# Moving the attention feature map (ELU + 1) from ScalarE and GpSimd onto VectorE, with the qkv PSUM bank and qk hand-offs re-synchronised

A Trainium2 kernel in raw Bass, reviewed for correctness before it was run.

## The reference

~~~python
import numpy as np
import jax
import jax.numpy as jnp
def _softmax(x, axis=-1):
    return jax.nn.softmax(x, axis=axis)
def _gelu(x):
    return jax.nn.gelu(x, approximate=True)
def _silu(x):
    return jax.nn.silu(x)
def _sigmoid(x):
    return jax.nn.sigmoid(x)
def _layernorm(x, axis=-1, eps=1e-05):
    m = jnp.mean(x, axis=axis, keepdims=True)
    v = jnp.var(x, axis=axis, keepdims=True)
    return (x - m) / jnp.sqrt(v + eps)
def _scatter_add(tgt, idx, src, axis=0):
    return tgt.at[idx].add(src)
def _segment_sum(src, seg, n):
    return jax.ops.segment_sum(src, seg, n)
kernel_name = 'mk_macaron_d1_jaxref_r8_f735e7'
def setup_inputs(seed: int=0):
    np.random.seed(seed)
    _w = jnp.asarray
    def _L0_attn_setup():
        import jax, jax.numpy as jnp
        import numpy as np
        D_MODEL = 128
        N_HEADS = 16
        D_HEAD = D_MODEL // N_HEADS
        EPS = 1e-06
        B, N = (1, 256)
        def _phi(x):
            return jax.nn.elu(x) + 1.0
        def _split_heads(y, b, n):
            return y.reshape(b, n, N_HEADS, D_HEAD).transpose(0, 2, 1, 3)
        key = jax.random.key(seed)
        ks = jax.random.split(key, 10)
        s = 1.0 / np.sqrt(D_MODEL)
        return {'x': jax.random.normal(ks[0], (B, N, D_MODEL), dtype=jnp.float32), 'mask': jnp.tril(jnp.ones((N, N), dtype=bool)), 'Wq': jax.random.normal(ks[1], (D_MODEL, D_MODEL), dtype=jnp.float32) * s, 'bq': jax.random.normal(ks[2], (D_MODEL,), dtype=jnp.float32) * s, 'Wk': jax.random.normal(ks[3], (D_MODEL, D_MODEL), dtype=jnp.float32) * s, 'bk': jax.random.normal(ks[4], (D_MODEL,), dtype=jnp.float32) * s, 'Wv': jax.random.normal(ks[5], (D_MODEL, D_MODEL), dtype=jnp.float32) * s, 'bv': jax.random.normal(ks[6], (D_MODEL,), dtype=jnp.float32) * s, 'Wo': jax.random.normal(ks[7], (D_MODEL, D_MODEL), dtype=jnp.float32) * s, 'bo': jax.random.normal(ks[8], (D_MODEL,), dtype=jnp.float32) * s}
    _L0_attn_in = _L0_attn_setup()
    def _L0_ffn_setup():
        import jax, jax.numpy as jnp
        import numpy as np
        NUM_EXPERTS = 8
        TOP_K = 2
        B, S, D, DF = (4, 256, 128, 512)
        key = jax.random.key(seed)
        ks = jax.random.split(key, 5)
        scale_in = 1.0 / np.sqrt(D)
        scale_ff = 1.0 / np.sqrt(DF)
        return {'x': jax.random.normal(ks[0], (B, S, D), dtype=jnp.float32), 'Wg': jax.random.normal(ks[1], (D, NUM_EXPERTS), dtype=jnp.float32) * scale_in, 'W1': jax.random.normal(ks[2], (NUM_EXPERTS, D, DF), dtype=jnp.float32) * scale_in, 'b1': jnp.zeros((NUM_EXPERTS, DF), dtype=jnp.float32), 'W2': jax.random.normal(ks[3], (NUM_EXPERTS, DF, D), dtype=jnp.float32) * scale_ff, 'b2': jnp.zeros((NUM_EXPERTS, D), dtype=jnp.float32)}
    _L0_ffn_in = _L0_ffn_setup()
    _d = {'L0_attn_x': _L0_attn_in['x'], 'L0_attn_mask': _L0_attn_in['mask'], 'L0_attn_Wq': _L0_attn_in['Wq'], 'L0_attn_bq': _L0_attn_in['bq'], 'L0_attn_Wk': _L0_attn_in['Wk'], 'L0_attn_bk': _L0_attn_in['bk'], 'L0_attn_Wv': _L0_attn_in['Wv'], 'L0_attn_bv': _L0_attn_in['bv'], 'L0_attn_Wo': _L0_attn_in['Wo'], 'L0_attn_bo': _L0_attn_in['bo'], 'L0_ffn_Wg': _L0_ffn_in['Wg'], 'L0_ffn_W1': _L0_ffn_in['W1'], 'L0_ffn_b1': _L0_ffn_in['b1'], 'L0_ffn_W2': _L0_ffn_in['W2'], 'L0_ffn_b2': _L0_ffn_in['b2']}
    _x0 = _d['L0_attn_x']
    _d['L0_attn_x'] = jax.random.normal(jax.random.fold_in(jax.random.key(seed), 1), (1, 2048, 128), dtype=_x0.dtype)
    del _x0
    return _d
def reference(L0_attn_x, L0_attn_mask, L0_attn_Wq, L0_attn_bq, L0_attn_Wk, L0_attn_bk, L0_attn_Wv, L0_attn_bv, L0_attn_Wo, L0_attn_bo, L0_ffn_Wg, L0_ffn_W1, L0_ffn_b1, L0_ffn_W2, L0_ffn_b2):
    def _L0_attn_ref(x, mask, Wq, bq, Wk, bk, Wv, bv, Wo, bo):
        import jax, jax.numpy as jnp
        import numpy as np
        D_MODEL = 128
        N_HEADS = 16
        D_HEAD = D_MODEL // N_HEADS
        EPS = 1e-06
        B, N = (1, 256)
        def _phi(x):
            return jax.nn.elu(x) + 1.0
        def _split_heads(y, b, n):
            return y.reshape(b, n, N_HEADS, D_HEAD).transpose(0, 2, 1, 3)
        b, n, _ = x.shape
        q = _phi(_split_heads(x @ Wq.T + bq, b, n))
        k = _phi(_split_heads(x @ Wk.T + bk, b, n))
        v = _split_heads(x @ Wv.T + bv, b, n)
        kv = jnp.einsum('bhnd,bhne->bhnde', k, v)
        kv_prefix = jnp.cumsum(kv, axis=2)
        k_prefix = jnp.cumsum(k, axis=2)
        numer = jnp.einsum('bhnd,bhnde->bhne', q, kv_prefix)
        denom = jnp.einsum('bhnd,bhnd->bhn', q, k_prefix)[..., None]
        out_heads = numer / (denom + EPS)
        merged = out_heads.transpose(0, 2, 1, 3).reshape(b, n, D_MODEL)
        return merged @ Wo.T + bo
    def _L0_ffn_ref(x, Wg, W1, b1, W2, b2):
        import jax, jax.numpy as jnp
        import numpy as np
        NUM_EXPERTS = 8
        TOP_K = 2
        B, S, D, DF = (4, 256, 128, 512)
        gate_logits = jnp.einsum('bsd,de->bse', x, Wg)
        top_w, top_i = jax.lax.top_k(gate_logits, TOP_K)
        top_w = jax.nn.softmax(top_w.astype(jnp.float32), axis=-1).astype(x.dtype)
        onehot = jax.nn.one_hot(top_i, NUM_EXPERTS, dtype=x.dtype)
        w_per_expert = jnp.einsum('bske,bsk->bse', onehot, top_w)
        results = jnp.zeros_like(x)
        for i in range(NUM_EXPERTS):
            h = jax.nn.gelu(jnp.einsum('bsd,df->bsf', x, W1[i]) + b1[i])
            out_i = jnp.einsum('bsf,fd->bsd', h, W2[i]) + b2[i]
            results = results + w_per_expert[..., i:i + 1] * out_i
        return results
    x = L0_attn_x
    x = x + 0.5 * _L0_ffn_ref(_layernorm(x, axis=-1), L0_ffn_Wg, L0_ffn_W1, L0_ffn_b1, L0_ffn_W2, L0_ffn_b2)
    x = x + _L0_attn_ref(_layernorm(x, axis=-1), L0_attn_mask, L0_attn_Wq, L0_attn_bq, L0_attn_Wk, L0_attn_bk, L0_attn_Wv, L0_attn_bv, L0_attn_Wo, L0_attn_bo)
    x = x + 0.5 * _L0_ffn_ref(_layernorm(x, axis=-1), L0_ffn_Wg, L0_ffn_W1, L0_ffn_b1, L0_ffn_W2, L0_ffn_b2)
    return x
_drawn_inputs = setup_inputs
def setup_inputs(seed=0):
    import zlib
    import numpy as np
    out = dict(_drawn_inputs(seed))
    spreads = {'L0_ffn_b1': (0.0, 0.1), 'L0_ffn_b2': (0.0, 0.1)}
    factors = {'L0_attn_bq': 22.089, 'L0_attn_bk': 26.072, 'L0_attn_Wq': 3.116}
    for name, (base, spread) in spreads.items():
        noise = np.random.default_rng([zlib.crc32(name.encode()), seed]).standard_normal(out[name].shape)
        drawn = base * np.exp(spread * noise) if base else spread * noise
        out[name] = jnp.asarray(drawn.astype(out[name].dtype))
    for name, factor in factors.items():
        out[name] = (out[name] * factor).astype(out[name].dtype)
    return out
~~~

## The kernel before

This version passed the check below.

Parts that the change does not touch are left out, as marked.

~~~python
from contextlib import ExitStack
import concourse.bass as bass
from concourse import mybir
F32 = mybir.dt.float32
F32R = mybir.dt.float32r
BF16 = mybir.dt.bfloat16
I32 = mybir.dt.int32
U32 = mybir.dt.uint32
ALU = mybir.AluOpType
ACT = mybir.ActivationFunctionType
AX = mybir.AxisListType
P = 128
RING = 3
def at_least(eng, sem, value):
    if isinstance(value, int) and value <= 0:
        return
    eng.wait_ge(sem, value)
def macaron_kernel(nc, x_d, Wa, ba, Wg, W1b, W2, b2, out_d):
    T, D = x_d.shape[1], x_d.shape[2]
    E, DF = W2.shape[0], W2.shape[1]
    H, DH = 16, D // 16
    NT = T // P
    FC = DF // P
    TOPK = 2
    NS = (TOPK * T + E * (P - 1)) // P
    QD = 3 * D
    VE = DH + 1
    LN_EPS, ATT_EPS = 1e-5, 1e-6
    CH = 4
    WARM_COUNTS, WARM_HOTS, WARM_INVERSE, WARM_EXPERTS, WARM_ATTENTION, WARM_PROJECT = 8, 4, 4, 8, 9, 4
    NC = NT // CH
    KT = TOPK * NT
    HOTS = ((0, 8), (8, 16), (16, 20))
    ACT_Q, POOL_Q = 20, 30
    assert D == P and NS % RING == 0 and T & (T - 1) == 0
    with ExitStack() as ctx:
        def sb(name, shape, dt=F32):
            return ctx.enter_context(nc.sbuf_tensor(name, shape, dt))
        def sem(name):
            return ctx.enter_context(nc.semaphore(name))
        banks = ctx.enter_context(nc.psum_tensor("banks", [P, 8, 512], F32))
# ... lines 42 to 137 left out
        neg = sb("neg", [P, 2, 2 * P])
        expo = sb("expo", [P, 2, 2 * P])
        qk = sb("qk", [P, 2, 2 * P])
        vx = sb("vx", [P, 2, VE, H])
        qT = sb("qT", [P, 2, P])
# ... lines 143 to 151 left out
        xn_rows = [nc.dram_tensor(f"xn_rows{f}", [T, D], F32).ap() for f in range(2)]
        y_rows = [nc.dram_tensor(f"y_rows{f}", [TOPK * T + NS * P, D], F32).ap() for f in range(2)]
        x_in = [sem(f"x_in{c}") for c in range(NC)]
        wg_in, w2_in, b2_in, attn_in = map(sem, ("wg_in", "w2_in", "b2_in", "attn_in"))
        w1b_in = [sem(f"w1b_in{r}") for r in range(RING)]
        experts_ready, expert_w_ready = sem("experts_ready"), sem("expert_w_ready")
        b2_blk_ready, w_all_ready, w_allT_ps, w_allT_sb = map(
            sem, ("b2_blk_ready", "w_all_ready", "w_allT_ps", "w_allT_sb"))
        b2_ps, b2_added, x_mid = sem("b2_ps"), sem("b2_added"), sem("x_mid")
        const_step, consts, blank_ready = sem("const_step"), sem("consts"), sem("blank_ready")
        center_ready, fold_ps, fold_sb, bo_added = map(sem, ("center_ready", "fold_ps", "fold_sb", "bo_added"))
        shift_step = sem("shift_step")
        dve_step = sem("dve_step")
        var_ready, std_ready, shift_ready = sem("var_ready"), sem("std_ready"), sem("shift_ready")
        xn_ready, xn_stored = sem("xn_ready"), sem("xn_stored")
        xnT_ps, xnT_sb, logits_ps = sem("xnT_ps"), sem("xnT_sb"), sem("logits_ps")
        chosen_ready, counts_ps, before_ps = sem("chosen_ready"), sem("counts_ps"), sem("before_ps")
        stats_ready = sem("stats_ready")
        att_var, att_rstd, ln3_root, ln3_step, ln3_ready = map(
            sem, ("att_var", "att_rstd", "ln3_root", "ln3_step", "ln3_ready"))
        hi_ready, pair_ready = sem("hi_ready"), sem("pair_ready")
        x_first, inter_ps = sem("x_first"), sem("inter_ps")
        hot_ready, back_ps, table_ready = sem("hot_ready"), sem("back_ps"), sem("table_ready")
        lo_ready, off_ready, act_hot_ready = sem("lo_ready"), sem("off_ready"), sem("act_hot_ready")
        gap_ready, gap_exp_ready = sem("gap_ready"), sem("gap_exp_ready")
        gathered = [sem(f"gathered{r}") for r in range(RING)]
        scattered = [sem(f"scattered{r}") for r in range(RING)]
        xg_ps, xg_sb, h_ps, h_biased, h_gelu = map(sem, ("xg_ps", "xg_sb", "h_ps", "h_biased", "h_gelu"))
        y_ps, y_sb = map(sem, ("y_ps", "y_sb"))
        y_loaded = [[sem(f"y_loaded{k}_{c}") for c in range(NC)] for k in range(TOPK)]
        xa_sb, xa_ps, xaT_sb, qkv_ps = map(sem, ("xa_sb", "xa_ps", "xaT_sb", "qkv_ps"))
        neg_sb, exp_sb, v_sb, phi_sb, relu_sb = map(sem, ("neg_sb", "exp_sb", "v_sb", "phi_sb", "relu_sb"))
        qT_ps, qT_sb, kv_sb, prefix_ps = map(sem, ("qT_ps", "qT_sb", "kv_sb", "prefix_ps"))
        state_ps, state_sb = map(sem, ("state_ps", "state_sb"))
        prod_sb, local_sb, nd_sb, den_sb, rden_sb = map(sem, ("prod_sb", "local_sb", "nd_sb", "den_sb", "rden_sb"))
        merged_sb, m_ps, mT_sb, proj_ps, x_attn = map(sem, ("merged_sb", "m_ps", "mT_sb", "proj_ps", "x_attn"))
        x_final, out_stored = sem("x_final"), sem("out_stored")
        spare_ready = sem("spare_ready")
        xg_bank = banks[:, 0, 0:P]
        def y_bank(r): return banks[:, 5 + r, 0:P]
        def h_bank(r): return banks[:, 2 + r, :]
        w_allT_bank = banks[:, 1, 0:P]
        def xnT_bank(c): return banks[:, 2 + c, :]
        PARTS = (((0, NT // 2), (NT // 2, NT)), ((0, NT - 2), (NT - 2, NT)))
        def logit_bank(f, k):
            bank, first = (((6, 0), (0, 0)), ((3, H * VE), (0, 0)))[f][k]
            return banks[:, bank, first:first + NT * E]
        def parts_done(f, k):
            return len(PARTS[0]) * f + k + 1
        before_bank = banks[:, 7, 0:NT * E]
        count_bank = banks[:, 1, 0:E]
        back_bank = banks[:, 0, 0:2 * NS]
        prefix_bank = banks[:, 0:3, 0:VE // 3 * P]
        qkv_bank = banks[:, 4, 0:QD]
        xa_bank, qT_bank, xn_bank = banks[:, 5, 0:P], banks[:, 5, P:2 * P], banks[:, 4, QD:QD + P]
        def xn_tail_bank(t): return banks[:, (1, 2, 4, 5)[t % 4], 0:P]
# ... lines 208 to 264 left out
        def _(pool):
# ... lines 266 to 270 left out
            g.memset(head_mask[:, :, :], 1.0).then_inc(const_step, 1)
            pool.wait_ge(const_step, 5)
            g.affine_select(out=ident[:, :], in_=ident[:, :], compare_op=ALU.not_equal, fill=1.0, base=0,
                            pattern=[[-1, P]], channel_multiplier=1).then_inc(consts, 1)
# ... lines 275 to 288 left out
            g.affine_select(out=head_mask[:, :, :], in_=head_mask[:, :, :], compare_op=ALU.is_ge, fill=0.0, base=0,
                            pattern=[[0, VE], [-DH, H]], channel_multiplier=1).then_inc(const_step, 1)
            pool.wait_ge(const_step, 6)
            g.affine_select(out=head_mask[:, :, :], in_=head_mask[:, :, :], compare_op=ALU.is_ge, fill=0.0,
                            base=DH - 1, pattern=[[0, VE], [DH, H]], channel_multiplier=-1).then_inc(consts, 1)
            g.memset(tile_mask[:, :], 1.0).then_inc(const_step, 1)
            pool.wait_ge(const_step, 7)
            g.affine_select(out=tile_mask[:, :], in_=tile_mask[:, :], compare_op=ALU.is_ge, fill=0.0, base=0,
                            pattern=[[-E, NT]], channel_multiplier=1).then_inc(const_step, 1)
            pool.wait_ge(const_step, 8)
            g.affine_select(out=tile_mask[:, :], in_=tile_mask[:, :], compare_op=ALU.is_ge, fill=0.0, base=E - 1,
                            pattern=[[E, NT]], channel_multiplier=-1).then_inc(const_step, 1)
# ... lines 301 to 306 left out
            g.memset(center[:, :], -1.0 / D).then_inc(const_step, 1)
            pool.wait_ge(const_step, 15)
            g.affine_select(out=center[:, :], in_=center[:, :], compare_op=ALU.not_equal, fill=1.0 - 1.0 / D, base=0,
                            pattern=[[-1, P]], channel_multiplier=1).then_inc(center_ready, 1)
            g.memset(vx[:, :, :, :], 1.0).then_inc(consts, 1)
            g.memset(state[:, :], 0.0).then_inc(consts, 1)
            pool.wait_ge(b2_in, 16 * NT)
            g.tensor_tensor(b2_blk[:, :, :], b2_rep[:, :].unsqueeze(1).to_broadcast([P, NT, P]),
                            tile_mask[:, :].unsqueeze(2).to_broadcast([P, NT, P]), ALU.mult).then_inc(b2_blk_ready, 1)
            def ffn_moves(f):
                for a in range(0, KT, KT // 4):
                    pool.wait_ge(hi_ready, 2 * f + 2 * a // KT + 1)
                    b = a + KT // 4
                    g.tensor_tensor(hi_val[:, a:b, 1, :], hi_hot[:, a:b, :],
                                    pair_no[:, a:b].unsqueeze(2).to_broadcast([P, KT // 4, NS]), ALU.mult).then_inc(pair_ready, 1)
                for q in range(POOL_Q, KT):
                    g.tensor_scalar(lo_hot[:, q, :], lane_no[:, :], lo_f[:, q:q + 1], None,
                                    ALU.is_equal).then_inc(pair_ready, 1)
                pool.wait_ge(xn_stored, 16 * (NC + NT * f))
                pool.wait_ge(table_ready, f + 1)
                lag = 7
                for n in range(NS + lag):
                    if n < NS:
                        at_least(pool, xg_ps, NS * f + n - RING + 1)
                        g.indirect_dma_start(
                            out=xg[:, n % RING, :], out_offset=None, in_=xn_rows[f][:, :],
                            in_offset=bass.IndirectOffsetOnAxis(ap=src_row[:, n:n + 1], axis=0),
                        ).then_inc(gathered[n % RING], 16)
                    i = n - lag
                    if i >= 0:
                        pool.wait_ge(y_sb, NS * f + i + 1)
                        g.indirect_dma_start(
                            out=y_rows[f][:, :],
                            out_offset=bass.IndirectOffsetOnAxis(ap=dst_row[:, i:i + 1], axis=0),
                            in_=y_tile[:, i % RING, :], in_offset=None,
                        ).then_inc(scattered[i % RING], 16)
            def reciprocal_root(k, a, b):
                pool.wait_ge(att_var, k + 1)
                g.tensor_tensor(rstd[:, a:b], var[:, a:b], minus_half[:, a:b], ALU.pow).then_inc(att_rstd, 1)
            ffn_moves(0)
            reciprocal_root(0, 0, CH)
            def outer(i):
                r = i % 2
                pool.wait_ge(relu_sb, i + 1)
                pool.wait_ge(exp_sb, i + 1)
                g.tensor_tensor(qk[:, r, :], qk[:, r, :], expo[:, r, :], ALU.add).then_inc(phi_sb, 1)
                pool.wait_ge(phi_sb, i + 1)
                pool.wait_ge(v_sb, i + 1)
                at_least(pool, prefix_ps, i - 1)
                k4 = qk[:, r, P:2 * P].rearrange("p (h d) -> p h d", h=H).unsqueeze(1).to_broadcast([P, DH, H, DH])
                v4 = vx[:, r, 0:DH, :].unsqueeze(3).to_broadcast([P, DH, H, DH])
                o4 = kv[:, r, :, :].rearrange("p e (h d) -> p e h d", h=H)
                g.tensor_tensor(o4, k4, v4, ALU.mult).then_inc(kv_sb, 1)
            def ln3_moments(b):
                t = b * CH
                pool.wait_ge(stats_ready, NT + t + CH)
                at_least(pool, ln3_ready, b)
                st = stats[:, t:t + CH, :]
                g.tensor_tensor(halves_3[:, :, :], st[:, :, 1:3], st[:, :, 4:6], ALU.add).then_inc(ln3_step, 1)
                g.tensor_tensor(apart_3[:, :], st[:, :, 1], st[:, :, 4], ALU.subtract).then_inc(ln3_step, 1)
                pool.wait_ge(ln3_step, b * 7 + 2)
                g.tensor_tensor(halves_3[:, :, :], halves_3[:, :, :], halves_scale[:, :, :], ALU.mult).then_inc(ln3_step, 1)
                g.tensor_tensor(apart_quarter_3[:, :], apart_3[:, :], quarter[:, :], ALU.mult).then_inc(ln3_step, 1)
                pool.wait_ge(ln3_step, b * 7 + 4)
                g.tensor_tensor(apart_3[:, :], apart_3[:, :], apart_quarter_3[:, :], ALU.mult).then_inc(ln3_step, 1)
                g.tensor_tensor(var_3[:, :], halves_3[:, :, 1], eps[:, :], ALU.add).then_inc(ln3_step, 1)
                pool.wait_ge(ln3_step, b * 7 + 6)
                g.tensor_tensor(var_3[:, :], var_3[:, :], apart_3[:, :], ALU.add).then_inc(ln3_step, 1)
                pool.wait_ge(ln3_step, b * 7 + 7)
                g.tensor_tensor(rstd_3[:, t:t + CH], var_3[:, :], minus_half[:, 0:CH], ALU.pow).then_inc(ln3_root, 1)
                pool.wait_ge(ln3_root, b + 1)
                g.tensor_tensor(shift_3[:, t:t + CH], halves_3[:, :, 0], rstd_3[:, t:t + CH], ALU.mult).then_inc(ln3_ready, 1)
            def add_bo(j):
                pool.wait_ge(xa_sb, 2 * j + 2)
                x2 = x[:, 2 * j:2 * j + 2, :]
                g.tensor_tensor(x2, x2, w_fold[:, QD:].unsqueeze(1).to_broadcast([P, 2, P]), ALU.add).then_inc(bo_added, 1)
            for i in range(NT):
                outer(i)
                if i == 0:
                    reciprocal_root(1, CH, NT)
                    pool.wait_ge(fold_sb, 2)
                if i % 2 == 0:
                    add_bo(i // 2)
                if i >= CH + 2 and i % CH == 2:
                    ln3_moments(i // CH - 1)
            ln3_moments(NC - 1)
            ffn_moves(1)
        @block.scalar
        def _(act):
            s = nc.scalar
            def ffn(f):
# ... lines 398 to 414 left out
                act.wait_ge(off_ready, f + 1)
                s.activation(lo_hot[:, ACT_Q:POOL_Q, :], off[:, :, :], ACT.Relu, scale=-1.0,
                             bias=tri[:, P - 1:P]).then_inc(act_hot_ready, 1)
                s.activation(warm[:, f, 0:1], tri[:, 0:1], ACT.Exp)
# ... lines 419 to 454 left out
                s.copy(xnT[:, (t % 2) * P:(t % 2 + 1) * P], bank).then_inc(xnT_sb, 1)
            def norm(i):
                if i == CH:
                    act.wait_ge(shift_ready, 2)
                at_least(act, xa_ps, i - 1)
                s.activation(xa[:, i % 2, :], x[:, i, :], ACT.Identity,
                             bias=shift[:, i:i + 1], scale=rstd[:, i:i + 1]).then_inc(xa_sb, 1)
            def pre(i):
                r = i % 2
                act.wait_ge(xa_ps, i + 1)
                at_least(act, qkv_ps, i - 1)
                s.copy(xaT[:, r, :], xa_bank).then_inc(xaT_sb, 1)
                act.wait_ge(qkv_ps, i + 1)
                at_least(act, exp_sb, i - 1)
                s.activation(neg[:, r, :], qkv_bank[:, 0:2 * P], ACT.Relu, scale=-1.0).then_inc(neg_sb, 1)
                at_least(act, kv_sb, i - 1)
                at_least(act, state_ps, i - 1)
                s.copy(vx[:, r, 0:DH, :], qkv_bank[:, 2 * P:QD].rearrange("p (h d) -> p d h", h=H)).then_inc(v_sb, 1)
                at_least(act, prod_sb, i - 1)
                s.activation(qk[:, r, :], qkv_bank[:, 0:2 * P], ACT.Relu).then_inc(relu_sb, 1)
                act.wait_ge(neg_sb, i + 1)
                at_least(act, phi_sb, i - 1)
                s.activation(expo[:, r, :], neg[:, r, :], ACT.Exp, scale=-1.0).then_inc(exp_sb, 1)
                if i >= 4:
                    turned_3(i - 4, xn_bank)
            def post(i):
                act.wait_ge(m_ps, i + 1)
                at_least(act, proj_ps, i - 1)
                s.copy(mT[:, i % 2, :], m_bank).then_inc(mT_sb, 1)
            act.wait_ge(consts, 14)
            act.wait_ge(shift_ready, 1)
            norm(0)
            norm(1)
            pre(0)
            pre(1)
            norm(2)
            NORM_LAG = 2 * CH
            for i in range(NT):
# ... lines 493 to 512 left out
        def _(dve):
# ... lines 514 to 519 left out
            def variance(a, b, done):
                me, mo = stats[:, a:b, 1], stats[:, a:b, 4]
                v.tensor_tensor(m_sum[:, a:b], me, mo, ALU.add).then_inc(dve_step, 1)
                v.tensor_tensor(v_sum[:, a:b], stats[:, a:b, 2], stats[:, a:b, 5], ALU.add).then_inc(dve_step, 1)
                steps[0] += 2
                link(v.tensor_tensor(m_dif[:, a:b], me, mo, ALU.subtract))
# ... lines 526 to 529 left out
                link(v.scalar_tensor_tensor(out=v_dif[:, a:b], in0=v_sum[:, a:b], scalar=1.0 / D, in1=v_dif[:, a:b],
                                            op0=ALU.mult, op1=ALU.add))
                v.tensor_scalar(var[:, a:b], v_dif[:, a:b], LN_EPS, None, ALU.add).then_inc(done, 1)
            def attention_shift(k, a, b):
                dve.wait_ge(att_rstd, k + 1)
                v.scalar_tensor_tensor(out=shift[:, a:b], in0=mean[:, a:b], scalar=-1.0, in1=rstd[:, a:b],
                                       op0=ALU.mult, op1=ALU.mult).then_inc(shift_step, 1)
                dve.wait_ge(shift_step, k + 1)
                v.tensor_scalar(shift[:, a:b], shift[:, a:b], 1.0, None, ALU.add).then_inc(shift_ready, 1)
            def gate_and_route(f):
                if f == 0:
                    dve.wait_ge(consts, 14)
                for k, (a, b) in enumerate(PARTS[f]):
# ... lines 543 to 552 left out
                    steps[0] += 2 * E - 1
                    if f == 1 and k == 0:
                        residual(NT - 1)
                        moments(NT - 1)
# ... lines 557 to 568 left out
                link(v.tensor_reduce(first_tile[:, :], below[:, :, :], AX.X, ALU.add))
                v.tensor_tensor(end_tile[:, :], first_tile[:, :], tiles_of[:, :], ALU.add).then_inc(dve_step, 1)
                steps[0] += 1
                link(v.tensor_scalar(first_tile[:, :], first_tile[:, :], float(P), None, ALU.mult))
# ... lines 573 to 577 left out
                with nc.allow_low_precision(reason="whole numbers below 2 ** 24, summed in float32"):
                    link(v.tensor_reduce(pos_i[:, :], picked[:, :, :, :].rearrange("p k t e -> p (k t) e"),
                                         AX.X, ALU.add))
                v.tensor_scalar(hi_i[:, :], pos_i[:, :], 7, None, ALU.logical_shift_right).then_inc(dve_step, 1)
                steps[0] += 1
# ... lines 583 to 599 left out
                link(v.tensor_tensor(past[:, :, :], slot_no[:, :].unsqueeze(2).to_broadcast([P, NS, E]),
                                     end_tile[:, :].unsqueeze(1).to_broadcast([P, NS, E]), ALU.is_ge))
                link(v.tensor_reduce(expert_f[:, :], past[:, :, :], AX.X, ALU.add))
                v.tensor_scalar(expert_i[:, :], expert_f[:, :], float(E - 1), None, ALU.min).then_inc(experts_ready, 1)
                dve.wait_ge(back_ps, f + 1)
# ... lines 605 to 609 left out
                link(v.scalar_tensor_tensor(out=row_f[:, :], in0=back[:, NS:2 * NS], scalar=float(P), in1=back[:, 0:NS],
                                            op0=ALU.mult, op1=ALU.add))
                link(v.scalar_tensor_tensor(out=dst_row[:, :], in0=row_f[:, :], scalar=-float(P), in1=empty[:, :],
                                            op0=ALU.add, op1=ALU.add))
                v.tensor_scalar(src_row[:, :], dst_row[:, :], T - 1, None, ALU.bitwise_and).then_inc(table_ready, 1)
                v.tensor_scalar(expert_w[:, :], expert_f[:, :], float(E - 1), float(DF), ALU.min, ALU.mult).then_inc(expert_w_ready, 1)
                both = logit[:, :, :].unsqueeze(1).to_broadcast([P, TOPK, NT, E])
                link(v.tensor_tensor(picked[:, :, :, :], is_rank[:, :, :, :], both, ALU.mult))
                link(v.tensor_reduce(top[:, :, :], picked[:, :, :, :], AX.X, ALU.add))
                if f == 0:
                    v.tensor_tensor(gap[:, :], top[:, 1, :], top[:, 0, :], ALU.subtract).then_inc(gap_ready, 1)
# ... lines 621 to 624 left out
                dve.wait_ge(gap_exp_ready, f + 1)
                link(v.tensor_scalar(gap_den[:, :], gap_exp[:, :], 1.0, 2.0, ALU.add, ALU.mult))
                link(v.reciprocal(half_w[:, 0, :], gap_den[:, :]))
                link(v.tensor_tensor(half_w[:, 1, :], half_w[:, 0, :], gap_exp[:, :], ALU.mult))
                link(v.tensor_tensor(w_pair[:, :, :, :], is_rank[:, :, :, :],
                                     half_w[:, :, :].unsqueeze(3).to_broadcast([P, TOPK, NT, E]), ALU.mult))
                v.tensor_tensor(w_all[:, :, :], w_pair[:, 0, :, :], w_pair[:, 1, :, :], ALU.add).then_inc(w_all_ready, 1)
            def experts(f):
                base = NS * f
                def hidden(i, r):
                    dve.wait_ge(h_ps, base + i + 1)
                    at_least(dve, h_gelu, base + i - RING + 1)
                    v.tensor_tensor(h_pre[:, r, :].rearrange("p (c n) -> p c n", c=FC),
                                    h_bank(r).rearrange("p (c n) -> p c n", c=FC),
                                    w1b[:, r, DF:DF + FC].unsqueeze(2).to_broadcast([P, FC, P]),
                                    ALU.add).then_inc(h_biased, 1)
                def output(j, r):
                    i = j * RING + r
                    dve.wait_ge(y_ps, base + i + 1)
                    at_least(dve, scattered[r], j * 16 + 16 * (NS // RING) * f)
                    v.tensor_copy(y_tile[:, r, :], y_bank(r)).then_inc(y_sb, 1)
                LAG = 2
                hidden(0, 0)
                hidden(1, 1)
                hidden(2, 2)
                output(0, 0)
                with dve.Fori(1, NS // RING) as j:
                    for r in range(RING):
                        hidden(j * RING + r, r)
                        output(j if r >= LAG else j - 1, (r - LAG) % RING)
                output(NS // RING - 1, RING - 2)
                output(NS // RING - 1, RING - 1)
            def combine(f):
                for c in range(NC):
                    dve.wait_ge(b2_ps, NC * f + c + 1)
                    xc = x[:, c * CH:(c + 1) * CH, :].rearrange("p t d -> p (t d)")
                    v.tensor_tensor(xc, banks[:, 2 + c, :], xc, ALU.add).then_inc(b2_added, 1)
                for t in range(NT):
                    if t % CH == 0:
                        dve.wait_ge(y_loaded[0][t // CH], 16 * (f + 1))
                        dve.wait_ge(b2_added, NC * f + t // CH + 1)
                        for u in range(t, t + CH):
                            v.scalar_tensor_tensor(out=x[:, u, :], in0=y_back[:, 0, u, :],
                                                   scalar=half_w[:, 0, u:u + 1], in1=x[:, u, :],
                                                   op0=ALU.mult, op1=ALU.add).then_inc(x_first, 1)
                        dve.wait_ge(y_loaded[1][t // CH], 16 * (f + 1))
                    dve.wait_ge(x_first, NT * f + t + 1)
                    v.scalar_tensor_tensor(out=x[:, t, :], in0=y_back[:, 1, t, :],
                                           scalar=half_w[:, 1, t:t + 1], in1=x[:, t, :],
                                           op0=ALU.mult, op1=ALU.add).then_inc(x_final if f else x_mid, 1)
                    if f == 0 and t:
                        dve.wait_ge(x_mid, t)
                        v.bn_stats(stats[:, t - 1, :], x[:, t - 1, :]).then_inc(stats_ready, 1)
                        if t == CH:
                            dve.wait_ge(stats_ready, CH)
                            variance(0, CH, att_var)
                    if f == 0 and t == 2 * CH - 2:
                        attention_shift(0, 0, CH)
                if f == 0:
                    dve.wait_ge(x_mid, NT)
                    v.bn_stats(stats[:, NT - 1, :], x[:, NT - 1, :]).then_inc(stats_ready, 1)
                    dve.wait_ge(stats_ready, NT)
                    variance(CH, NT, att_var)
            v.memset(blank[:, :], 0.0).then_inc(blank_ready, 1)
            def start_half(half):
                a, b = half * NT // 2, (half + 1) * NT // 2
                for t in range(a, b):
                    if t % CH == 0:
                        dve.wait_ge(x_in[t // CH], 16)
                    v.bn_stats(stats[:, t, :], x[:, t, :]).then_inc(dve_step, 1)
                steps[0] += b - a
                dve.wait_ge(dve_step, steps[0])
                variance(a, b, var_ready)
                dve.wait_ge(std_ready, half + 1)
                link(v.reciprocal(rstd[:, a:b], std[:, a:b]))
# ... lines 700 to 707 left out
            def attend(i):
                r = i % 2
                dve.wait_ge(prefix_ps, i + 1)
                at_least(dve, local_sb, i)
                q4 = qk[:, r, 0:P].unsqueeze(1).unsqueeze(1).to_broadcast([P, 3, VE // 3, P])
                v.tensor_tensor(prod[:, :].rearrange("p (b e n) -> p b e n", b=3, n=P),
                                prefix_bank.rearrange("p b (e n) -> p b e n", n=P), q4, ALU.mult).then_inc(prod_sb, 1)
                dve.wait_ge(prod_sb, i + 1)
                at_least(dve, nd_sb, i)
                v.tensor_reduce(local[:, :, :].rearrange("p e h -> p (e h)"),
                                prod[:, :].rearrange("p (g d) -> p g d", d=DH), AX.X, ALU.add).then_inc(local_sb, 1)
                dve.wait_ge(local_sb, i + 1)
                dve.wait_ge(inter_ps, i + 1)
                v.tensor_tensor(nd[:, :, :].rearrange("p e h -> p (e h)"), inter_bank,
                                local[:, :, :].rearrange("p e h -> p (e h)"), ALU.add).then_inc(nd_sb, 1)
                if i:
                    residual(i - 1)
                dve.wait_ge(nd_sb, i + 1)
                v.tensor_scalar(den[:, :], nd[:, DH, :], ATT_EPS, None, ALU.add).then_inc(den_sb, 1)
                dve.wait_ge(state_ps, i + 1)
                v.tensor_tensor(state[:, :], state_bank, head_mask[:, :, :].rearrange("p e h -> p (e h)"),
                                ALU.mult).then_inc(state_sb, 1)
                dve.wait_ge(den_sb, i + 1)
                v.reciprocal(rden[:, :], den[:, :]).then_inc(rden_sb, 1)
                if i:
                    moments(i - 1)
                dve.wait_ge(rden_sb, i + 1)
                at_least(dve, m_ps, i - 1)
                v.tensor_tensor(merged[:, r, :].rearrange("p (h d) -> p d h", h=H), nd[:, 0:DH, :],
                                rden[:, :].unsqueeze(1).to_broadcast([P, DH, H]), ALU.mult).then_inc(merged_sb, 1)
                if i == 0:
                    attention_shift(1, CH, NT)
            def residual(i):
                dve.wait_ge(bo_added, i // 2 + 1)
                dve.wait_ge(proj_ps, i + 1)
                v.tensor_tensor(x[:, i, :], proj_bank, x[:, i, :], ALU.add).then_inc(x_attn, 1)
            def moments(i):
                dve.wait_ge(x_attn, i + 1)
                v.bn_stats(stats[:, i, :], x[:, i, :]).then_inc(stats_ready, 1)
            for i in range(NT):
                attend(i)
            gate_and_route(1)
            experts(1)
            combine(1)
        @block.tensor
        def _(pe):
            mm = nc.tensor.matmul
            def keep_warm(n, bank=6):
                for _ in range(n):
                    mm(banks[:, bank, :], blank[:, 0:P], blank[:, :], start=True, stop=True)
            pe.wait_ge(blank_ready, 1)
            pe.wait_ge(consts, 14)
            def gate():
                def turn(c):
                    for t in range(c * CH, (c + 1) * CH):
                        pe.wait_ge(xn_ready, t + 1)
                        last = pe.transpose(xnT_bank(c)[:, (t % CH) * P:(t % CH + 1) * P], xn[:, t, :], ident[:, :])
                    last.then_inc(xnT_ps, 1)
                def logits(c):
# ... lines 767 to 818 left out
            def experts(f):
# ... lines 820 to 850 left out
                def step(j, r, last=False):
                    i = j * RING + r
                    if not (last and r + 2 >= RING):
                        transposed_rows(j, r, 2)
                    if not (last and r + 1 >= RING):
                        hidden(j, r, 1)
                    if not (isinstance(i, int) and i == 0):
                        output(i - 1, (r - 1) % RING)
                transposed_rows(0, 0, 0)
# ... lines 860 to 881 left out
            experts(0)
            wqkv = w_fold[:, 0:QD]
            def turn_3(t, bank):
                pe.wait_ge(x_attn, t + 1)
                at_least(pe, xnT_sb, NC + t)
                pe.transpose(bank, x[:, t, :], ident[:, :]).then_inc(xnT_ps, 1)
            def gate_3(t, part=0, done=False):
                pe.wait_ge(xnT_sb, NC + t + 1)
                last = mm(logit_bank(1, part)[:, t * E:(t + 1) * E], xnT[:, (t % 2) * P:(t % 2 + 1) * P], wg_mid[:, :],
                          start=True, stop=True)
                if done:
                    last.then_inc(logits_ps, 1)
            def turn_x(i):
                pe.wait_ge(xa_sb, i + 1)
                at_least(pe, xaT_sb, i)
                at_least(pe, qT_sb, i - 1)
                pe.transpose(xa_bank, xa[:, i % 2, :], ident[:, :]).then_inc(xa_ps, 1)
            def project(i):
                at_least(pe, relu_sb, i)
                if i >= 4:
                    turn_3(i - 4, xn_bank)
                pe.wait_ge(xaT_sb, i + 1)
                mm(qkv_bank, xaT[:, i % 2, :], wqkv, start=True, stop=True).then_inc(qkv_ps, 1)
            def turn_m(i):
                pe.wait_ge(merged_sb, i + 1)
                at_least(pe, x_attn, i)
                pe.transpose(m_bank, merged[:, i % 2, :], ident[:, :]).then_inc(m_ps, 1)
            def out_proj(i):
                pe.wait_ge(mT_sb, i + 1)
                mm(proj_bank, mT[:, i % 2, :], w_attn[:, QD:], start=True, stop=True).then_inc(proj_ps, 1)
            def attn(i):
                r = i % 2
                lead = i + 2 < NT
                pe.wait_ge(phi_sb, i + 1)
                pe.wait_ge(xaT_sb, min(i + 2, NT))
                pe.transpose(qT_bank, qk[:, r, 0:P], ident[:, :]).then_inc(qT_ps, 1)
                pe.wait_ge(kv_sb, i + 1)
                at_least(pe, prod_sb, i)
                n = VE // 3
                for b in range(2):
                    mm(prefix_bank[:, b, :], tri[:, :], kv[:, r, b * n:(b + 1) * n, :].rearrange("p e n -> p (e n)"),
                       start=True, stop=True)
                mm(prefix_bank[:, 2, 0:2 * P], tri[:, :], kv[:, r, 2 * n:, :].rearrange("p e n -> p (e n)"),
                   start=True, stop=True)
                mm(prefix_bank[:, 2, 2 * P:], tri[:, :], qk[:, r, P:2 * P], start=True, stop=True).then_inc(prefix_ps, 1)
                if i:
                    turn_m(i - 1)
                if lead:
                    turn_x(i + 2)
                pe.wait_ge(qT_sb, i + 1)
                if i:
                    pe.wait_ge(state_sb, i)
                at_least(pe, nd_sb, i)
                if i >= 3:
                    gate_3(i - 3)
                mm(inter_bank, qT[:, r, :], state[:, :], start=True, stop=True).then_inc(inter_ps, 1)
                if i:
                    out_proj(i - 1)
                if lead:
                    project(i + 2)
                mm(state_bank, qk[:, r, P:2 * P], vx[:, r, :, :].rearrange("p e h -> p (e h)"),
                   start=(i == 0), stop=True, skip_group_check=True).then_inc(state_ps, 1)
                if not lead:
                    pe.wait_ge(relu_sb, NT)
                    turn_3(i - 2, xn_bank)
            pe.wait_ge(x_mid, 1)
            keep_warm(WARM_ATTENTION)
            for i in range(2):
                turn_x(i)
                project(i)
                if i == 0:
                    keep_warm(WARM_PROJECT)
            for i in range(NT):
                attn(i)
            pe.wait_ge(nd_sb, NT)
            gate_3(NT - 3, done=True)
            turn_m(NT - 1)
            turn_3(NT - 2, xn_tail_bank(NT - 2))
            out_proj(NT - 1)
            gate_3(NT - 2, part=1)
            turn_3(NT - 1, xn_tail_bank(NT - 1))
            gate_3(NT - 1, part=1, done=True)
            route(1)
            experts(1)
_INS = ['L0_attn_x', 'W_attn', 'b_attn', 'L0_ffn_Wg', 'W1b', 'L0_ffn_W2', 'L0_ffn_b2']
def kernel(**inputs):
# ... lines 968 to 973 left out
    E, D, DF = W1.shape
# ... lines 975 to 978 left out
    for name in _INS:
        a = _np.ascontiguousarray(inputs[name])
        arrays[f"in_{name}"] = a
        args.append(nc.dram_tensor(f"in_{name}", a.shape, _mybir.dt.from_np(a.dtype), kind="ExternalInput").ap())
    shape = inputs['L0_attn_x'].shape
    out = nc.dram_tensor("out_0", shape, _mybir.dt.float32, kind="ExternalOutput").ap()
# ... lines 985 to 988 left out
~~~

## The change

The feature map relu(x) + exp(min(x, 0)) used a ScalarE Relu pass into `qk` and a GpSimd add of `expo`. The new version replaces both with one VectorE `scalar_tensor_tensor` that reads `qkv_bank` from PSUM, takes the maximum with 0, adds `expo` and writes `qk`. `phi(0)` is issued inside the tail of `combine(0)`, and `phi(i + 1)` is issued ahead of `attend(i)`, so the map stays one tile in front of the attention work. The `relu_sb` semaphore disappears, and TensorE now waits on `phi_sb` and `exp_sb` before it refills the qkv bank.

~~~diff
--- before.py
+++ after.py
@@ -179,9 +179,9 @@
         xg_ps, xg_sb, h_ps, h_biased, h_gelu = map(sem, ("xg_ps", "xg_sb", "h_ps", "h_biased", "h_gelu"))
         y_ps, y_sb = map(sem, ("y_ps", "y_sb"))
         y_loaded = [[sem(f"y_loaded{k}_{c}") for c in range(NC)] for k in range(TOPK)]
         xa_sb, xa_ps, xaT_sb, qkv_ps = map(sem, ("xa_sb", "xa_ps", "xaT_sb", "qkv_ps"))
-        neg_sb, exp_sb, v_sb, phi_sb, relu_sb = map(sem, ("neg_sb", "exp_sb", "v_sb", "phi_sb", "relu_sb"))
+        neg_sb, exp_sb, v_sb, phi_sb = map(sem, ("neg_sb", "exp_sb", "v_sb", "phi_sb"))
         qT_ps, qT_sb, kv_sb, prefix_ps = map(sem, ("qT_ps", "qT_sb", "kv_sb", "prefix_ps"))
         state_ps, state_sb = map(sem, ("state_ps", "state_sb"))
         prod_sb, local_sb, nd_sb, den_sb, rden_sb = map(sem, ("prod_sb", "local_sb", "nd_sb", "den_sb", "rden_sb"))
         merged_sb, m_ps, mT_sb, proj_ps, x_attn = map(sem, ("merged_sb", "m_ps", "mT_sb", "proj_ps", "x_attn"))
@@ -346,11 +346,8 @@
             ffn_moves(0)
             reciprocal_root(0, 0, CH)
             def outer(i):
                 r = i % 2
-                pool.wait_ge(relu_sb, i + 1)
-                pool.wait_ge(exp_sb, i + 1)
-                g.tensor_tensor(qk[:, r, :], qk[:, r, :], expo[:, r, :], ALU.add).then_inc(phi_sb, 1)
                 pool.wait_ge(phi_sb, i + 1)
                 pool.wait_ge(v_sb, i + 1)
                 at_least(pool, prefix_ps, i - 1)
                 k4 = qk[:, r, P:2 * P].rearrange("p (h d) -> p h d", h=H).unsqueeze(1).to_broadcast([P, DH, H, DH])
@@ -469,10 +466,8 @@
                 s.activation(neg[:, r, :], qkv_bank[:, 0:2 * P], ACT.Relu, scale=-1.0).then_inc(neg_sb, 1)
                 at_least(act, kv_sb, i - 1)
                 at_least(act, state_ps, i - 1)
                 s.copy(vx[:, r, 0:DH, :], qkv_bank[:, 2 * P:QD].rearrange("p (h d) -> p d h", h=H)).then_inc(v_sb, 1)
-                at_least(act, prod_sb, i - 1)
-                s.activation(qk[:, r, :], qkv_bank[:, 0:2 * P], ACT.Relu).then_inc(relu_sb, 1)
                 act.wait_ge(neg_sb, i + 1)
                 at_least(act, phi_sb, i - 1)
                 s.activation(expo[:, r, :], neg[:, r, :], ACT.Exp, scale=-1.0).then_inc(exp_sb, 1)
                 if i >= 4:
@@ -653,8 +648,15 @@
                         hidden(j * RING + r, r)
                         output(j if r >= LAG else j - 1, (r - LAG) % RING)
                 output(NS // RING - 1, RING - 2)
                 output(NS // RING - 1, RING - 1)
+            def phi(i):
+                dve.wait_ge(exp_sb, i + 1)
+                at_least(dve, local_sb, i - 1)
+                at_least(dve, kv_sb, i - 1)
+                at_least(dve, state_ps, i - 1)
+                v.scalar_tensor_tensor(out=qk[:, i % 2, :], in0=qkv_bank[:, 0:2 * P], scalar=0.0, in1=expo[:, i % 2, :],
+                                       op0=ALU.max, op1=ALU.add).then_inc(phi_sb, 1)
             def combine(f):
                 for c in range(NC):
                     dve.wait_ge(b2_ps, NC * f + c + 1)
                     xc = x[:, c * CH:(c + 1) * CH, :].rearrange("p t d -> p (t d)")
@@ -677,8 +679,10 @@
                         v.bn_stats(stats[:, t - 1, :], x[:, t - 1, :]).then_inc(stats_ready, 1)
                         if t == CH:
                             dve.wait_ge(stats_ready, CH)
                             variance(0, CH, att_var)
+                    if f == 0 and t == NT - 3:
+                        phi(0)
                     if f == 0 and t == 2 * CH - 2:
                         attention_shift(0, 0, CH)
                 if f == 0:
                     dve.wait_ge(x_mid, NT)
@@ -744,8 +748,10 @@
             def moments(i):
                 dve.wait_ge(x_attn, i + 1)
                 v.bn_stats(stats[:, i, :], x[:, i, :]).then_inc(stats_ready, 1)
             for i in range(NT):
+                if i + 1 < NT:
+                    phi(i + 1)
                 attend(i)
             gate_and_route(1)
             experts(1)
             combine(1)
@@ -896,9 +902,10 @@
                 at_least(pe, xaT_sb, i)
                 at_least(pe, qT_sb, i - 1)
                 pe.transpose(xa_bank, xa[:, i % 2, :], ident[:, :]).then_inc(xa_ps, 1)
             def project(i):
-                at_least(pe, relu_sb, i)
+                at_least(pe, phi_sb, i)
+                at_least(pe, exp_sb, i)
                 if i >= 4:
                     turn_3(i - 4, xn_bank)
                 pe.wait_ge(xaT_sb, i + 1)
                 mm(qkv_bank, xaT[:, i % 2, :], wqkv, start=True, stop=True).then_inc(qkv_ps, 1)
@@ -941,9 +948,9 @@
                     project(i + 2)
                 mm(state_bank, qk[:, r, P:2 * P], vx[:, r, :, :].rearrange("p e h -> p (e h)"),
                    start=(i == 0), stop=True, skip_group_check=True).then_inc(state_ps, 1)
                 if not lead:
-                    pe.wait_ge(relu_sb, NT)
+                    pe.wait_ge(phi_sb, NT)
                     turn_3(i - 2, xn_bank)
             pe.wait_ge(x_mid, 1)
             keep_warm(WARM_ATTENTION)
             for i in range(2):
~~~

## The check

The check is the build for the chip, then a run in the instruction-level simulator with its race detector on. The run must end, and the outputs must be finite and agree with the reference within bounds. The ways it can end:

A. it passes
B. a data race: two accesses to the same memory (SBUF, PSUM or DRAM) that nothing orders, a PSUM bank conflict among them
C. a semaphore race: a wait that different increments can meet, or an increment or clear that is not ordered with a wait and can change what the wait sees
D. deadlock or hang: instructions wait on each other for ever, whether the build finds the cycle, the simulator stops, or the run times out
E. NaN or inf turns up in an output or on the way
F. wrong values: finite, but they differ from the reference by more than the check allows
G. a read of memory that was never written or still holds another tile's data, or an access out of bounds
H. the build refuses the kernel: no space, an operand or instruction that the hardware rules do not allow, or a check of the builder such as low-precision accumulation
I. the chip stops the program with an error

## The review, before the run

**Bank 4, the place that deserves the least trust.** `qkv_bank = banks[:, 4, 0:QD]` and `xn_bank = banks[:, 4, QD:QD + P]` share one 2 KiB bank: columns 0..383 and 384..511, on all 128 partitions. Before the change, ScalarE was the only reader of either during attention. Now VectorE reads columns 0..255 in `phi(i)`.

- TensorE against VectorE is closed. `project(i)` waits `at_least(pe, phi_sb, i)` before both `turn_3(i - 4, xn_bank)` and the qkv matmul. The tail waits `pe.wait_ge(phi_sb, NT)`.
- TensorE against ScalarE is closed. `exp_sb` follows the `neg` and `vx` reads in ScalarE order, and `turn_3` waits `xnT_sb` at NC + t.
- ScalarE against VectorE is not closed by any visible line. In `pre(i)` with i >= 4, ScalarE issues exp(i) with `then_inc(exp_sb, 1)` and then `turned_3(i - 4, xn_bank)`, a copy out of bank 4. `phi(i)` is released by that same `exp_sb` value, i + 1.
- The transpose for i - 4 precedes the qkv matmul, so its data is already there and both reads can start together.
- No path orders the pair. `phi(i)` waits on `exp_sb`, `local_sb`, `kv_sb` and `state_ps`, and none of them follows `turned_3(i - 4)`. Nothing visible makes `turned_3(i - 4)` wait on `phi_sb` at i + 1.
- This recurs for i = 4..15. The columns differ, but the Trainium skill's PSUM page says two engines on one bank and quadrant collide even when both only read and the columns are disjoint. Whether the detector counts read against read is the open question.

**`qk` slots (i % 2).** `phi(i)` overwrites tile i - 2.
- VectorE's product is covered by `local_sb >= i - 1`.
- GpSimd's outer product is covered by `kv_sb >= i - 1`.
- TensorE's transpose, prefix and state matmuls are covered by `state_ps >= i - 1`, since the state matmul is last in `attn(i - 2)`.
- The read in `attend(i)` is ordered by `phi_sb`, then TensorE, then `prefix_ps`. Safe.

**`expo` slots.** ScalarE waits `phi_sb >= i - 1` before rewriting, so `phi(i - 2)` has finished reading. Safe.

**`vx` and `kv`.** Their waits are unchanged. Dropping ScalarE's wait on `prod_sb` is harmless because ScalarE no longer writes `qk`.

**Counts.** `phi(0)` runs once, at t = NT - 3 = 13 with f == 0. The loop issues `phi(1)` to `phi(15)`. That makes 16 increments of `phi_sb`, all from VectorE, and the largest wait is NT = 16. No semaphore race appears.

**Deadlock.**
- `phi(0)` at t = 13 needs exp(0), which needs `shift_ready` 1. `attention_shift(0, 0, CH)` supplies that at t = 6. TensorE only needs `x_mid` 1.
- `project(1)` then waits for `phi(0)`, and `phi(1)` precedes `attend(0)`.
- In general `phi(i + 1)` needs `project(i + 1)` and the state matmul in `attn(i - 1)`. Those need `phi(i)` and `attend(i - 2)`, both earlier on VectorE.
- `att_var` 2 is signalled before `phi(1)`, so GpSimd's `reciprocal_root(1, CH, NT)` can finish and release `attention_shift(1, CH, NT)`.
- `ln3_moments(0)` follows `outer(6)` and needs `moments(3)`, issued in `attend(4)` before `phi(6)`. No cycle found.

**Start of attention.** `combine(0)` reads banks 2..5, but `pe.wait_ge(x_mid, 1)` comes after all four of those adds on VectorE.

**Operands and numerics.** There is one PSUM input, one SBUF input and an immediate, all at partition 0 and float32. max(x, 0) + expo is the same arithmetic as before. No uninitialised read is visible.

**Omitted lines.** A leftover use of `relu_sb` would break the build, but this is unlikely.

Everything except the two-engine read of bank 4 is closed by a line.

Chances: A 0.43, B 0.49, C 0.01, D 0.03, E 0.005, F 0.01, G 0.005, H 0.015, I 0.005.
Forecast: B.

## The result

The version failed with a data race.

~~~text
PsumBankConflict: PSUM bank conflict (core 0): DVE READ(banks) and the earlier Activation READ(banks) both use PSUM bank 4, partitions 0-31, and nothing orders them: the earlier instruction is Activation instruction #133 and engine DVE is only synchronized with Activation instructions through #132. Two engines may not access one 2048-byte PSUM bank within the same 32-partition quadrant at the same time, reads included and whether or not their bytes overlap (here partitions 0-127 on Activation and 0-127 on DVE): the bank is one single-ported RAM per partition and the hardware does not arbitrate. On trn2 the NEFF runs to completion and NRT reports TRAINIUM_NC_ERROR_TYPE_PSUM_COLLISION (NRT_EXEC_COMPLETED_WITH_ERR, code 1004), a colliding read can return corrupted data and a colliding Activation or DVE write is mostly dropped; measured for every pairing of a PE write, an Activation read or write and a DVE read or write in one block, clean across quadrants and across banks. Order the two with a semaphore wait, or put them on different banks. (neuron-cc's scheduler fences such pairs, in a pass concourse does not run; Tile serializes the accesses to each PSUM bank.)
Prior Instruction I-1523 : ACT TensorCopy wait:S[xnT_ps]>=5 out=[dt.float32@xnT_set:[[2048, 128], [1, 128]]] in=[dt.float32@banks_set+2432:[[4096, 128], [1, 128]]]  update:S[xnT_sb]++1
Current Instruction I-2383 : DVE TensorScalarPtr wait:S[state_ps]>=3 out=[dt.float32@qk_set:[[512, 128], [1, 256]]] in=[dt.float32@banks_set+2048:[[4096, 128], [1, 256]], 0, dt.float32@expo_set:[[512, 128], [1, 256]]] op0=AluOpType.max reverse0=False op1=AluOpType.add reverse1=False apply_transpose=False is_tensor_scalar_addr=False is_scalar_tensor_tensor=True is_tensor_tensor_scan=False negate_second_output=False  update:S[phi_sb]++1
~~~

## The repair

A later version passed the same check. Against the failing version:

~~~diff
--- before.py
+++ after.py
@@ -461,23 +461,23 @@
                 act.wait_ge(xa_ps, i + 1)
                 at_least(act, qkv_ps, i - 1)
                 s.copy(xaT[:, r, :], xa_bank).then_inc(xaT_sb, 1)
                 act.wait_ge(qkv_ps, i + 1)
                 at_least(act, exp_sb, i - 1)
                 s.activation(neg[:, r, :], qkv_bank[:, 0:2 * P], ACT.Relu, scale=-1.0).then_inc(neg_sb, 1)
                 at_least(act, kv_sb, i - 1)
                 at_least(act, state_ps, i - 1)
                 s.copy(vx[:, r, 0:DH, :], qkv_bank[:, 2 * P:QD].rearrange("p (h d) -> p d h", h=H)).then_inc(v_sb, 1)
+                if i >= 4:
+                    turned_3(i - 4, xn_bank)
                 act.wait_ge(neg_sb, i + 1)
                 at_least(act, phi_sb, i - 1)
                 s.activation(expo[:, r, :], neg[:, r, :], ACT.Exp, scale=-1.0).then_inc(exp_sb, 1)
-                if i >= 4:
-                    turned_3(i - 4, xn_bank)
             def post(i):
                 act.wait_ge(m_ps, i + 1)
                 at_least(act, proj_ps, i - 1)
                 s.copy(mT[:, i % 2, :], m_bank).then_inc(mT_sb, 1)
             act.wait_ge(consts, 14)
             act.wait_ge(shift_ready, 1)
             norm(0)
             norm(1)
             pre(0)
~~~

## Which parts matter

Each of these was run through the same check:

- only the part of the repair at lines 470 to 470 (from `act.wait_ge(neg_sb, i + 1)`) of the failing version: failed with a data race ("RaceCondition: Single-core race (core 0) / WRITE(xnT) without proper synchronization with prior op WRITE(xnT) which is Activation instruction #132, but this WRITE is only synchronized with Activation instructions through #130. / Prior Instruction I-1520 : ACT TensorCopy wait:S[xnT_ps]>=5 out=[dt.float32@xnT_set:[[2048, 128], [1, 128]]] in=[dt.float32@banks_set+2432:[[4096, 128], [1, 128]]]  update:S[xnT_sb]++1")
- only the part of the repair at lines 473 to 474 (from `if i >= 4:`) of the failing version: deadlocked ("DeadlockException: Deadlock detected! / simulate(): machine quiescent with 18 timeline(s) still parked — deadlock: /   core 0 I-1534: parked on SemWait { wait: SyncWait { sync_type: semaphore, id: 182, ant_name: Some("qkv_ps"), wait_mode: sem_ge_imm, wait_value: Some(6), wait_reg: None }, receive_overhead_ns: 4 }")

## Why

**The fault.** `qkv_bank = banks[:, 4, 0:QD]` and `xn_bank`, which is `banks[:, 4, QD:QD + P]`, are two column ranges of PSUM bank 4, and both span all 128 partitions. Before the change ScalarE was the only engine that read either one during attention. The new `phi(i)` makes VectorE a second reader through `in0=qkv_bank[:, 0:2 * P]`.

In the failing `pre(i)`, ScalarE issues the exponential with `.then_inc(exp_sb, 1)` and only then `turned_3(i - 4, xn_bank)`. `phi(i)` is released by `dve.wait_ge(exp_sb, i + 1)`, so it waits for the instruction just before the bank read.

**Reading the message.**
- The prior ACT copy reads `banks_set+2432`. That is 2048 + 384, the start of `xn_bank`. It waits for `xnT_ps` >= 5, and with NC = 4 this is `turned_3(0)`, called from `pre(4)`.
- The VectorE instruction waits for `state_ps` >= 3, which is i - 1 for i = 4, so it is `phi(4)`. It reads `banks_set+2048`, the start of `qkv_bank`.
- `phi(4)` waits for `exp_sb` >= 5, the exponential of `pre(4)`. "Only synchronized with Activation instructions through #132" therefore makes that exponential #132 and the copy #133.

The other waits of `phi(4)` do not help. `local_sb`, `kv_sb` and `state_ps` at 3 reach back to tile 2. TensorE's first wait on the copy of tile 0 is `gate_3(0)`, in `attn(3)`, which follows the state matmul of `attn(2)`. The same pattern exists for i = 4 to 15, which is 12 trips.

**The repair.** It moves the two lines of `turned_3` above the exponential. The `exp_sb` increment now comes after every bank 4 read of that trip in ScalarE's order, so `phi(i)` is ordered behind them.

The opposite direction was already closed. `project(i)` waits `at_least(pe, phi_sb, i)` before `turn_3(i - 4, xn_bank)`, so the copy of trip i cannot meet `phi(i - 1)`. This is a real ordering of the two reads and does not merely hide the pair from the checker.

**The parts.** The two hunks are one move, and neither half stands alone.
- With only the insertion, the copy is issued twice per trip, and the second write of `xnT` races the first. The numbers fit: `neg` is #130, `vx` #131 and the first copy #132. Of the waits ahead of the second copy, the `neg_sb` wait reaches furthest, to #130.
- With only the deletion, no copy runs in `pre`. In `attn(3)`, TensorE comes to `gate_3(0)`, which waits for `xnT_sb` >= 5, before `project(5)`. It stops there. `project(0)` to `project(4)` have brought `qkv_ps` to 5, so ScalarE parks in `pre(5)` on `qkv_ps` >= 6, the value in the message.

Both halves are needed, and no line of the repair is unrelated to the fault.

**Not settled.** The part runs do not isolate the reordering from the duplicated or missing copy. A different cure, such as making `phi(i)` wait for `xnT_sb`, was not run. The body of `turned_3` is mostly left out. That its earlier place is safe for the `xnT` slots rests on the passing run and on the copy's wait for `xnT_ps`, which `turn_3(t)` raises after `gate_3(t - 1)` in TensorE's order for t of at least 1.

## On a chip

Yes, whenever the two reads overlap in time: the Trainium skill's PSUM page measures ScalarE read against VectorE read on one bank and quadrant as a collision, at disjoint columns too, with status 1004 and mostly wrong data returned. Here that can corrupt `qk` or `xnT`; how often the two would overlap on a chip is not shown.

## The review in hindsight

The forecast and the cause were both right. The deciding step was to notice that the change adds an engine to a bank, then to test each engine pair separately. It found that "`phi(i)` is released by that same `exp_sb` value, i + 1" while the copy stands after the increment. It also checked that `local_sb`, `kv_sb` and `state_ps` cannot cover the copy, and its range i = 4 to 15 includes the reported trip, i = 4.

One doubt was left open: "Whether the detector counts read against read is the open question." It kept the chance of passing at 0.43. For the chip the question was already answered by the page the review cited. The tool message answers it for the checker with "reads included and whether or not their bytes overlap".

## What to carry to other kernels

When an operation moves to another engine, list every PSUM bank it now reads or writes and every other tensor placed in that bank, because disjoint columns and read-only access give no protection. For each engine pair, find the semaphore value that releases the newcomer and check that each bank access by the other engine either is ordered before that increment, by its earlier place in the same stream if a compute instruction or a drain carries the increment, or through a chain of waits, or waits until the newcomer's access has finished. A move of an instruction is a deletion and an insertion together; here each half alone failed in its own way.
